# A change to a kernel

A Trainium2 kernel in Tile for eight cores. Each change is traced through the code before it is run; then its result is given, and at the end why.

## The inputs

From the reference program:

~~~python
kernel_name = 'mk_macaron_d1_jaxref_r8_2dfe1f'
_drawn_inputs = setup_float32
def setup_float32(seed: int=0):
    np.random.seed(seed)
    _w = jnp.asarray
    def _L0_attn_setup():
        import jax, jax.numpy as jnp
        import numpy as np
        HEADS = 16
        DIM_HEAD = 64
        SEG = 64
        THETA = 10000.0
        NEG_INF = -1e+30
        def _rotate_half(t):
            t2 = t.reshape(*t.shape[:-1], t.shape[-1] // 2, 2)
            return jnp.stack((-t2[..., 1], t2[..., 0]), axis=-1).reshape(t.shape)
        key = jax.random.key(0)
        ks = jax.random.split(key, 4)
        b, n, d = (2, 512, 128)
        dim_inner = HEADS * DIM_HEAD
        seq = jax.random.normal(ks[0], (b, n, d), dtype=jnp.float32)
        g_norm = jnp.ones((d,), dtype=jnp.float32)
        W_qkv = jax.random.normal(ks[1], (d, 3 * dim_inner), dtype=jnp.float32) * d ** (-0.5)
        W_out = jax.random.normal(ks[2], (dim_inner, d), dtype=jnp.float32) * dim_inner ** (-0.5)
        pm = jax.random.normal(ks[3], (2, HEADS, 16, DIM_HEAD), dtype=jnp.float32) * 0.02
        return {'seq': seq, 'g_norm': g_norm, 'W_qkv': W_qkv, 'W_out': W_out, 'pm': pm}
    _L0_attn_in = _L0_attn_setup()
    def _L0_ffn_setup():
        import jax, jax.numpy as jnp
        import numpy as np
        D_MODEL = 128
        N_EXPERTS = 8
        TOP_K = 2
        HIDDEN = 4 * D_MODEL
        key = jax.random.key(0)
        ks = jax.random.split(key, 6)
        B, S = (2, 256)
        x = jax.random.normal(ks[0], (B, S, D_MODEL), dtype=jnp.float32)
        shared_w1 = jax.random.normal(ks[1], (HIDDEN, D_MODEL), dtype=jnp.float32) * 0.02
        shared_w2 = jax.random.normal(ks[2], (D_MODEL, HIDDEN), dtype=jnp.float32) * 0.02
        experts_w1 = jax.random.normal(ks[3], (N_EXPERTS, HIDDEN, D_MODEL), dtype=jnp.float32) * 0.02
        experts_w2 = jax.random.normal(ks[4], (N_EXPERTS, D_MODEL, HIDDEN), dtype=jnp.float32) * 0.02
        gate_w = jax.random.normal(ks[5], (N_EXPERTS, D_MODEL), dtype=jnp.float32) * 0.02
        return {'x': x, 'shared_w1': shared_w1, 'shared_w2': shared_w2, 'experts_w1': experts_w1, 'experts_w2': experts_w2, 'gate_w': gate_w}
    _L0_ffn_in = _L0_ffn_setup()
    _d = {'L0_attn_seq': _L0_attn_in['seq'], 'L0_attn_g_norm': _L0_attn_in['g_norm'], 'L0_attn_W_qkv': _L0_attn_in['W_qkv'], 'L0_attn_W_out': _L0_attn_in['W_out'], 'L0_attn_pm': _L0_attn_in['pm'], 'L0_ffn_shared_w1': _L0_ffn_in['shared_w1'], 'L0_ffn_shared_w2': _L0_ffn_in['shared_w2'], 'L0_ffn_experts_w1': _L0_ffn_in['experts_w1'], 'L0_ffn_experts_w2': _L0_ffn_in['experts_w2'], 'L0_ffn_gate_w': _L0_ffn_in['gate_w']}
    _x0 = _d['L0_attn_seq']
    _d['L0_attn_seq'] = jax.random.normal(jax.random.fold_in(jax.random.key(0), 1), (8, 256, 128), dtype=_x0.dtype)
    del _x0
    return _d
def setup_float32(seed=0):
    import zlib
    import numpy as np
    out = dict(_drawn_inputs(seed))
    spreads = {'L0_attn_g_norm': (1.0, 0.2)}
    factors = {'L0_attn_pm': 31.897}
    for name, (base, spread) in spreads.items():
        noise = np.random.default_rng([zlib.crc32(name.encode()), seed]).standard_normal(out[name].shape)
        drawn = base * np.exp(spread * noise) if base else spread * noise
        out[name] = jnp.asarray(drawn.astype(out[name].dtype))
    for name, factor in factors.items():
        out[name] = (out[name] * factor).astype(out[name].dtype)
    return out
def setup_inputs():
    return {k: jnp.asarray(v).astype(jnp.bfloat16) for k, v in setup_float32(0).items()}
~~~

## The kernel

This version passes the check below.

~~~python
import numpy as np
import ml_dtypes
import concourse.bass as bass
import concourse.tile as tile
from concourse import mybir
BF = mybir.dt.bfloat16
F32 = mybir.dt.float32
AF = mybir.ActivationFunctionType
OP = mybir.AluOpType
AX = mybir.AxisListType
NEG = -1.0e30
BIG = 3.0e38
EPS_LN = 1e-5
EPS_RMS = float(np.finfo(np.float32).eps)
NWARM = 17
EPS_ATT = EPS_RMS * EPS_LN / (1.0 + EPS_RMS)
ALL = [list(range(8))]
def input_shard_spec():
    return {"L0_attn_seq": (("core_a", "core_b", "hbm"), None, None)}
def _consts():
    p = np.arange(128)
    c = p % 32
    t = np.arange(256)
    inv = 1.0 / (np.float32(10000.0) ** (np.arange(0, 64, 2, dtype=np.float32) / np.float32(64)))
    ang = t[None, :].astype(np.float32) * inv[c][:, None]
    cos, sin = np.cos(ang), np.sin(ang)
    i64 = np.arange(64)
    mask = np.where(i64[None, :] <= (p % 64)[:, None], 0.0, NEG)
    maskT = np.zeros((128, 64))
    maskT[64:] = np.where(i64[:, None] <= i64[None, :], 0.0, NEG)
    idd = np.concatenate([np.eye(64)] * 2)
    lsel = np.zeros((128, 4, 2, 64))
    psel = np.zeros((128, 2, 4, 16))
    dlt = np.zeros((128, 4))
    for seg in range(2):
        for h4 in range(4):
            for g in range(4):
                r = 32 * seg + h4 * 4 + g
                lsel[r, h4, seg] = -1.0
                psel[r, seg, h4] = -1.0
                dlt[r, g] = 1.0
    lsel[64:] = np.eye(64)[:, None, None, :]
    rt = np.zeros((128, 4, 64))
    rt[64:] = maskT[64:, None, :]
    hm = np.zeros((128, 8))
    sm = np.zeros((128, 2))
    for r in range(128):
        hm[r, r // 32] = 1.0
        hm[r, 4 + (r // 16) % 4] = 1.0
        sm[r, r // 64] = 1.0
    parts = [("ident", np.eye(128)), ("hm", hm), ("idd", idd), ("dlt", dlt), ("sm", sm), ("mask", mask), ("cos", cos), ("sin", sin),
             ("lsel", lsel.reshape(128, -1)), ("psel", psel.reshape(128, -1)), ("rt", rt.reshape(128, -1)), ("rt1", rt.reshape(128, -1))]
    off, o = {}, 0
    for n, a in parts:
        off[n] = (o, o + a.shape[1])
        o += a.shape[1]
    arr = np.concatenate([a for _, a in parts], axis=1).astype(ml_dtypes.bfloat16)
    return arr, off
def kernel(tc, ins, outs):
    nc = tc.nc
    with tc.tile_pool(name="w", bufs=1) as wp, tc.tile_pool(name="sb", bufs=1) as sb, \
            tc.tile_pool(name="wk", bufs=2) as wk:
        _body(nc, tc, ins, outs, wp, sb, wk)
def _body(nc, tc, ins, outs, wp, sb, wk):
    pp = tc.psum_pool(name="ps", bufs=1)
    ppool = pp.__enter__()
    ps = dict(n=0, h=[], y=[])
    def banks(h=None, y=None, hl="", yl=""):
        ps["h"], ps["y"] = h or ps["h"], y or ps["y"]
        ps["hl"], ps["yl"] = [int(c) for c in hl], [int(c) for c in yl]
    def bank(kind):
        if ps[kind + "l"]:
            return ps[kind + "l"].pop(0)
        ps[kind].append(ps[kind].pop(0))
        return ps[kind][-1]
    banks(hl="020020420420", yl="456" "6745" "67676767453")
    def ptile(shape, dt, b):
        ps["n"] += 1
        return ppool.tile(shape, dt, name=f"ps{ps['n']}", offset=2048 * b)
    def hps():
        return ptile([128, 2, 512], F32, bank("h"))
    def yps(shape=(128, 512), dt=F32):
        return ptile(list(shape), dt, bank("y"))
    arr, off = _consts()
    NA = off["hm"][1]
    cd = nc.inline_tensor(arr, name="kconst")
    xin = ins["L0_attn_seq"][0].rearrange("(c p) d -> p c d", p=128)
    xbf = sb.tile([128, 2, 128], BF, name="xbf")
    nc.sync.dma_start(out=xbf[:], in_=xin)
    warm = wp.tile([128, 256], BF, name="warm")
    nc.vector.memset(warm[:], 0.0)
    tiny = wp.tile([1, 8], F32, name="tiny")
    nc.scalar.activation(tiny[:, 0:1], warm[0:1, 0:1], AF.Silu)
    cst = wp.tile([128, arr.shape[1]], BF, name="cst")
    nc.scalar.dma_start(out=cst[:, 0:NA], in_=cd[:, 0:NA])
    def C(n, rows=slice(0, 128)):
        a, b = off[n]
        return cst[rows, a:b]
    ident = C("ident")
    gw = wp.tile([8, 128], BF, name="gw")
    nc.scalar.dma_start(out=gw[:], in_=ins["L0_ffn_gate_w"][:, :])
    gn = wp.tile([128, 1], BF, name="gn")
    nc.scalar.dma_start(out=gn[:], in_=ins["L0_attn_g_norm"].rearrange("(d o) -> d o", o=1))
    pmk = wp.tile([16, 1024], BF, name="pmk")
    nc.scalar.dma_start(out=pmk[:].rearrange("p (h d) -> p h d", d=64), in_=ins["L0_attn_pm"][0].rearrange("h p d -> p h d"))
    s1n = wp.tile([128, 4, 128], BF, name="s1n")
    nc.scalar.dma_start(out=s1n[:], in_=ins["L0_ffn_shared_w1"].rearrange("(p c) d -> p c d", c=4))
    s2n = wp.tile([128, 512], BF, name="s2n")
    nc.scalar.dma_start(out=s2n[:], in_=ins["L0_ffn_shared_w2"][:, :])
    w1T, w2T = [], []
    w1d = ins["L0_ffn_experts_w1"].rearrange("e h d -> (e h) d")
    w2d = ins["L0_ffn_experts_w2"].rearrange("e d h -> (e d) h")
    pmv = wp.tile([128, 4, 64], BF, name="pmv")
    def pm_loads():
        for s in range(2):
            nc.gpsimd.dma_start(out=pmv[64 * s:64 * s + 64], in_=ins["L0_attn_pm"][1].rearrange("(g h) p d -> (h p) g d", h=4))
    w1t, w2t = [], []
    for lo in range(0, 8, 2):
        w1t.append(wp.tile([128, 1, 1024], BF, name=f"w1_{lo}"))
        w2t.append(wp.tile([128, 4, 256], BF, name=f"w2_{lo}"))
        for r in range(2):
            w1T.append(lambda c, a=w1t[-1], r=r: a[:, 0, r * 512 + c * 128: r * 512 + c * 128 + 128])
            w2T.append(lambda c, b=w2t[-1], r=r: b[:, c, r * 128:(r + 1) * 128])
    for w, k in ((1, 0), (2, 0), (1, 1), (2, 1), (1, 2), (1, 3), (2, 2), (2, 3)):
        if w == 1:
            nc.sync.dma_start_transpose(out=w1t[k][:], in_=w1d[k * 1024:k * 1024 + 1024, :])
        else:
            nc.sync.dma_start_transpose(out=w2t[k][:], in_=w2d[k * 256:k * 256 + 256, :])
    sw1 = wp.tile([128, 4, 128], BF, name="sw1")
    sw2 = wp.tile([128, 4, 128], BF, name="sw2")
    w1T.append(lambda c: sw1[:, c, :])
    w2T.append(lambda c: sw2[:, c, :])
    wq = wp.tile([128, 3072], BF, name="wq")
    nc.sync.dma_start(out=wq[:, 0:2048], in_=ins["L0_attn_W_qkv"][:, 0:2048])
    nc.sync.dma_start(out=cst[:, NA:], in_=cd[:, NA:])
    nc.sync.dma_start(out=wq[:, 2048:3072], in_=ins["L0_attn_W_qkv"][:, 2048:3072])
    wo = wp.tile([128, 8, 128], BF, name="wo")
    nc.sync.dma_start(out=wo[:], in_=ins["L0_attn_W_out"].rearrange("(c p) d -> p c d", p=128))
    mhalf = wp.tile([128, 2], F32, name="mhalf")
    nc.gpsimd.memset(mhalf[:], -0.5)
    mv = wp.tile([128, 2, 8], F32, name="mv")
    nc.gpsimd.memset(mv[:], -BIG)
    lx = wp.tile([128, 2, 16], F32, name="lx")
    nc.gpsimd.memset(lx[:], -BIG)
    lsel, psel = C("lsel").rearrange("p (h j) -> p h j", j=128), C("psel")
    RT = [C(n).rearrange("p (g i) -> p g i", i=64) for n in ("rt", "rt1")]
    m2, vaug = [], []
    for T in range(2):
        c = wp.tile([128, 32], BF, name=f"m2_{T}")
        nc.gpsimd.memset(c[:], 0.0)
        m2.append(c)
        c = wp.tile([128, 16, 65], BF, name=f"vaug{T}")
        nc.gpsimd.memset(c[:, :, 64:65], 1.0)
        vaug.append(c)
    gwT = wp.tile([128, 8], BF, name="gwT")
    def ln_stats(xts, eps):
        n = len(xts)
        mvv = wk.tile([128, 2, 2], F32, name="bnag", tag="bnag")
        sts = []
        for xt in xts:
            st = wk.tile([128, 6], F32, name="bnst", tag="bnst")
            nc.vector.bn_stats(st[:], xt)
            sts.append(st)
        for i in range(n):
            nc.vector.bn_aggr(mvv[:, i], sts[i][:])
        rs = wk.tile([128, 2], F32, name="rs", tag="rs")
        nc.vector.tensor_scalar(mvv[:, 0:n, 1], mvv[:, 0:n, 1], scalar1=eps, scalar2=None, op0=OP.add)
        nc.gpsimd.tensor_tensor(rs[:, 0:n], mvv[:, 0:n, 1], mhalf[:, 0:n], OP.pow)
        return [(mvv[:, i], rs[:, i:i + 1]) for i in range(n)]
    def ln_xn(xt, mr):
        xn = wk.tile([128, 128], BF, name="xn", tag="xn")
        nc.vector.tensor_scalar(xn[:], xt, scalar1=mr[0][:, 0:1], scalar2=mr[1], op0=OP.subtract, op1=OP.mult)
        return xn
    def ln_tr(xn, big=False):
        if big:
            tp = hps()[:, 0, 0:64].bitcast(BF)
        else:
            tp = yps((128, 128), BF)[:]
        nc.tensor.transpose(tp, xn[:], ident)
        return tp
    def ln_evac(dst, tp, scale=None):
        if scale is None:
            nc.vector.tensor_copy(dst, tp)
        else:
            nc.vector.tensor_scalar(dst, tp, scalar1=scale, scalar2=None, op0=OP.mult)
    def gate_pe(xnTs):
        lp = yps()
        for i, x in enumerate(xnTs):
            nc.tensor.matmul(lp[:, i * 8:i * 8 + 8], x, gwT[:], start=True, stop=True, skip_group_check=True)
        return lp
    def gating(lp, Ts):
        n, t0 = len(Ts), Ts[0]
        L = lx[:, t0:t0 + n]
        nc.vector.tensor_copy(L[:, :, 0:8], lp[:, 0:8 * n].rearrange("p (n e) -> p n e", e=8))
        yield
        m8 = wk.tile([128, 2, 8], F32, name="m8", tag="m8")
        for i in range(n):
            nc.vector.max(m8[:, i], L[:, i, 0:8])
        d = wk.tile([128, 2], F32, name="gd", tag="gd")
        nc.gpsimd.tensor_tensor(d[:, 0:n], m8[:, 0:n, 0], m8[:, 0:n, 1], OP.subtract)
        w = wk.tile([128, 2, 8], F32, name="gw2", tag="gw2")
        for i in range(n):
            nc.gpsimd.tensor_scalar(w[:, i], L[:, i, 0:8], scalar1=m8[:, i, 0:1], scalar2=2.0, op0=OP.is_ge, op1=OP.mult)
        nc.gpsimd.tensor_scalar(w[:, 0:n], w[:, 0:n], scalar1=-1.0, scalar2=None, op0=OP.add)
        yield
        nc.vector.tensor_copy(mv[:, t0:t0 + n, 0:2], m8[:, 0:n, 0:2])
        yield
        L2 = wk.tile([128, 2, 16], F32, name="L2", tag="L2")
        for i in range(n):
            nc.vector.match_replace(out=L2[:, i], in_to_replace=mv[:, t0 + i], in_values=L[:, i], imm_value=BIG)
        q = wk.tile([128, 2, 8], F32, name="gq", tag="gq")
        nc.gpsimd.tensor_scalar(q[:, 0:n], L2[:, 0:n, 0:8], scalar1=1.0e38, scalar2=0.25, op0=OP.is_ge, op1=OP.mult)
        nc.gpsimd.tensor_tensor(w[:, 0:n], w[:, 0:n], q[:, 0:n], OP.mult)
        yield
        th = wk.tile([128, 2], F32, name="gp", tag="gp")
        nc.scalar.activation(th[:, 0:n], d[:, 0:n], AF.Tanh, scale=0.5)
        yield
        gt = wk.tile([128, 2, 8], F32, name="gt", tag="gt", bufs=3)
        for i in range(n):
            nc.vector.scalar_tensor_tensor(gt[:, i], w[:, i], th[:, i:i + 1], q[:, i], op0=OP.mult, op1=OP.add)
            gts[Ts[i]] = gt[:, i]
        yield
    def steps(g, n):
        for _ in range(n):
            next(g)
    GROUPS = [(0, 1), (2, 3), (8,), (4, 5), (6, 7)]
    def ffn_h(xnT, es, parts=1):
        n = 4 * len(es)
        hs = wk.tile([128, 8, 128], BF, name="hs", tag="hs", bufs=7)
        if parts == 1:
            hvs = [hps()[:].rearrange("p a (b t) -> p (a b) t", t=128)]
        else:
            b = bank("h")
            hvs = [ptile([128, 4, 128], F32, b + k)[:] for k in range(2)]
        m = n // parts
        for k, hv in enumerate(hvs):
            for i in range(m):
                j = k * m + i
                nc.tensor.matmul(hv[:, i, :], w1T[es[j // 4]](j % 4), xnT, start=True, stop=True)
            nc.scalar.activation(hs[:, k * m:k * m + m], hv[:, 0:m], AF.Silu)
        return hs
    def ffn_y(hs, es, gtf, src, acc, last=None, defer=None, accb=None):
        yp = yps()
        for k, e in enumerate(es):
            for c in range(4):
                nc.tensor.matmul(yp[:, k * 128:(k + 1) * 128], hs[:, k * 4 + c, :], w2T[e](c), start=(k == 0 and c == 0),
                                 stop=True, skip_group_check=True)
        def add(k, e):
            gt = gtf() if callable(gtf) else gtf
            y = yp[:, k * 128:(k + 1) * 128]
            if accb is not None and e % 2:
                if e == 1:
                    nc.vector.tensor_scalar(accb, y, scalar1=gt[:, e:e + 1], scalar2=None, op0=OP.mult)
                else:
                    nc.vector.scalar_tensor_tensor(accb, y, gt[:, e:e + 1], accb, op0=OP.mult, op1=OP.add)
                return
            if accb is not None and e == 8:
                nc.vector.scalar_tensor_tensor(acc, y, 0.5, acc, op0=OP.mult, op1=OP.add)
                nc.vector.tensor_tensor(last, acc, accb, OP.add)
                return
            o = last if (last is not None and e == es[-1]) else acc
            nc.vector.scalar_tensor_tensor(o, y, 0.5 if e == 8 else gt[:, e:e + 1], src if e == 0 else acc, op0=OP.mult, op1=OP.add)
        for k, e in enumerate(es):
            if defer is None:
                add(k, e)
            else:
                defer.append(lambda k=k, e=e: add(k, e))
    hmf = wp.tile([128, 8], F32, name="hmf")
    gnf = wp.tile([128, 1], F32, name="gnf")
    pk = wp.tile([128, 4, 2, 16], BF, name="pk")
    pkb = wp.tile([128, 8, 4, 16], BF, name="pkb")
    pmvb = wp.tile([128, 4, 4, 65], BF, name="pmvb")
    QK = [wp.tile([128, 4, 4, 2, 80], BF, name=f"QK{T}") for T in range(2)]
    pkv = pk[:].rearrange("p g e k -> p (g e) k")
    def consts0():
        pps = yps()
        for g in range(4):
            for e in range(2):
                nc.tensor.matmul(pps[:, (g * 2 + e) * 16:(g * 2 + e) * 16 + 16], pmk[:, g * 256 + e: (g + 1) * 256: 2],
                                 C("ident", slice(0, 16))[:, 0:16], start=True, stop=True)
        nc.vector.tensor_copy(pk[:].rearrange("p a b c -> p (a b c)"), pps[:, 0:128])
        nc.vector.tensor_copy(hmf[:], C("hm"))
    def consts1():
        pm_loads()
        for T in range(2):
            for s in range(2):
                nc.gpsimd.tensor_copy(QK[T][:, :, 2:4, s, 64:80], pk[:])
        for k in range(4):
            nc.gpsimd.tensor_copy(pmvb[:, k, :, 64], hmf[:, 4:8])
    def consts2():
        nc.vector.tensor_scalar(gnf[:], gn[:], scalar1=float((1.0 + EPS_RMS) ** -0.5), scalar2=None, op0=OP.mult)
        for h in range(4):
            nc.vector.tensor_scalar(pkb[:, :, h, :], pkv, scalar1=hmf[:, h:h + 1], scalar2=None, op0=OP.mult)
    def consts3(x, eng):
        eng.tensor_scalar(pmvb[:, :, x, 0:64], pmv[:], scalar1=hmf[:, 4 + x:5 + x], scalar2=None, op0=OP.mult)
    every = [sb.tile([128, 8, 128], BF, name=f"every{T}") for T in range(2)]
    o = outs[0].rearrange("r (c a b) d -> c r a (b d)", c=2, a=16)
    x3, x3b = ([sb.tile([128, 128], F32, name=f"x3{n}_{T}") for T in range(2)] for n in "ab")
    xfT = [sb.tile([128, 128], BF, name=f"xfT_{T}") for T in range(2)]
    yo = [sb.tile([128, 128], BF, name=f"yo{T}") for T in range(2)]
    xaT = [sb.tile([128, 128], BF, name=f"xaT{T}") for T in range(2)]
    x2 = [sb.tile([128, 128], F32, name=f"x2_{T}") for T in range(2)]
    st8 = [dict() for _ in range(2)]
    def qk_pe(T, u, split=False):
        if split:
            hvs = [yps()[:].rearrange("p (b t) -> p b t", t=128) for _ in range(2)]
        else:
            hp = hps()
            hvs = [hp[:, k].rearrange("p (b t) -> p b t", t=128) for k in range(2)]
        qs = wk.tile([128, 8, 128], BF, name="qs", tag="qs", bufs=3)
        st8[T]["qs", u] = qs
        for w in range(2):
            ra = wk.tile([128, 8, 128], BF, name=f"r{w}", tag=f"r{w}")
            st8[T]["r", u, w] = ra
        for k in range(2):
            g = 2 * u + k
            for j, (base, e) in enumerate(((0, 0), (0, 1), (1024, 0), (1024, 1))):
                nc.tensor.matmul(hvs[k][:, j, :], wq[:, base + g * 256 + e: base + (g + 1) * 256: 2], xaT[T][:], start=True, stop=True)
            if split:
                nc.scalar.copy(qs[:, 4 * k:4 * k + 4], hvs[k])
        if not split:
            nc.scalar.copy(qs[:], hp[:].rearrange("p a (b t) -> p (a b) t", t=128))
    def rope_mul(T, u, w, eng=None, part=(0, 8)):
        a, b = part
        cs = C(("cos", "sin")[w])[:, T * 128:(T + 1) * 128].unsqueeze(1).to_broadcast([128, b - a, 128])
        (eng or nc.vector).tensor_tensor(st8[T]["r", u, w][:, a:b], st8[T]["qs", u][:, a:b], cs, OP.mult)
    def rope_add(T, u, w, eng):
        dst = QK[T][:, 2 * u:2 * u + 2].rearrange("p g j s k -> p (g j) s k")[:, :, :, 0:64]
        a, b = (st8[T]["r", u, i][:].rearrange("p j (s k) -> p j s k", k=64) for i in range(2))
        eng.tensor_tensor(dst[:, w::2], a[:, w::2], b[:, 1 - w::2], OP.add if w else OP.subtract)
    def v_pe(T):
        for n in range(2):
            yp = yps()
            nc.tensor.matmul(yp[:], xaT[T][:], wq[:, 2048 + n * 512: 2048 + (n + 1) * 512], start=True, stop=True)
            nc.scalar.copy(vaug[T][:, 8 * n:8 * n + 8, 0:64], yp[:].rearrange("p (b d) -> p b d", d=64))
    def hd(pair, h4):
        return pair[h4 // 2][:, h4 % 2]
    def s_mask(T):
        pr = [hps(), hps()]
        st8[T]["s"] = pr
        for h4 in range(4):
            Sv = hd(pr, h4)[:, 0:320].rearrange("p (g k) -> p g k", k=80)
            nc.tensor.matmul(Sv[:, :, 0:64], ident, C("mask").unsqueeze(1).to_broadcast([128, 4, 64]), start=True, stop=True, skip_group_check=True)
    def s_main(T, u):
        pr = st8[T]["s"]
        for g in (2 * u, 2 * u + 1):
            for e in range(2):
                for h4 in range(4):
                    r = slice(32 * h4, 32 * h4 + 32)
                    Sv = hd(pr, h4)[:, 0:320].rearrange("p (g k) -> p g k", k=80)
                    for s in range(2):
                        nc.tensor.matmul(Sv[s * 64:s * 64 + 64, g, :], QK[T][r, g, e, s, 0:64], QK[T][r, g, 2 + e, s, :],
                                         start=False, stop=True, skip_group_check=True, tile_position=(32 * h4, 64 * s))
    def s_max(T, i):
        nc.vector.tensor_reduce(m2[T][:, 8 * i:8 * i + 8], st8[T]["s"][i][:, :, 0:320].rearrange("p a (g k) -> p a g k", k=80), AX.X, OP.max)
    def m_t(T):
        mt = yps()
        for s in range(2):
            nc.tensor.matmul(mt[32 * s:32 * s + 32, 0:64], m2[T][64 * s:64 * s + 64], C("idd")[64 * s:64 * s + 64], start=True, stop=True,
                             skip_group_check=True, tile_position=(64 * s, 32 * s))
        nc.vector.tensor_tensor(RT[T][0:64], mt[0:64, 0:64].unsqueeze(1).to_broadcast([64, 4, 64]),
                                C("dlt", slice(0, 64)).unsqueeze(2).to_broadcast([64, 4, 64]), OP.mult)
    def st_pk(T):
        avt = yps()
        st8[T]["ta"] = avt
        for g in range(4):
            for e in range(2):
                for s in range(2):
                    nc.tensor.matmul(avt[64 * s:64 * s + 64, g * 64:(g + 1) * 64], pkb[:, 2 * g + e].rearrange("p a b -> p (a b)"), QK[T][:, g, e, s, 0:64],
                                     start=(g == 0 and e == 0), stop=True, skip_group_check=True, tile_position=(0, 64 * s))
    def st_main(T, i):
        hp = hps()
        st8[T]["t", i] = hp
        for g in range(4):
            for e in range(2):
                for k in range(2):
                    r = slice(64 * i + 32 * k, 64 * i + 32 * k + 32)
                    for s in range(2):
                        nc.tensor.matmul(hp[s * 64:s * 64 + 64, k, g * 64:(g + 1) * 64], QK[T][r, g, 2 + e, s, 0:64], QK[T][r, g, e, s, 0:64],
                                         start=(g == 0 and e == 0), stop=True, skip_group_check=True, tile_position=(64 * i + 32 * k, 64 * s))
    def st_sub(T):
        nc.tensor.matmul(st8[T]["ta"][:, 0:256], psel, RT[T], start=False, stop=True, skip_group_check=True)
        for h4 in range(4):
            nc.tensor.matmul(st8[T]["t", h4 // 2][:, h4 % 2, 0:256], lsel[:, h4], RT[T], start=False, stop=True, skip_group_check=True)
    def exps(T):
        ex = wk.tile([128, 4, 256], BF, name="at", tag="at")
        apm = wk.tile([128, 256], BF, name="apm", tag="apm")
        nc.scalar.activation(apm[:], st8[T]["ta"][:, 0:256], AF.Exp, scale=0.125)
        for k in range(2):
            for i in range(2):
                nc.scalar.activation(ex[:, 2 * i:2 * i + 2, k * 128:k * 128 + 128], st8[T]["t", i][:, :, k * 128:k * 128 + 128], AF.Exp, scale=0.125)
        st8[T]["e"] = (ex, apm)
    def av_pe(T, i):
        ex, apm = st8[T]["e"]
        hp = hps()
        st8[T]["av", i] = hp
        for k in range(2):
            g = 2 * i + k
            for s in range(2):
                nc.tensor.matmul(hp[s * 64:s * 64 + 64, k, 0:260], apm[64 * s:64 * s + 64, g * 64:(g + 1) * 64],
                                 pmvb[64 * s:64 * s + 64, g].rearrange("p a b -> p (a b)"), start=True, stop=True,
                                 skip_group_check=True, tile_position=(64 * s, 64 * s))
        for k in range(2):
            g = 2 * i + k
            for h4 in range(4):
                for s in range(2):
                    nc.tensor.matmul(hp[s * 64:s * 64 + 64, k, h4 * 65:(h4 + 1) * 65], ex[s * 64:s * 64 + 64, h4, g * 64:(g + 1) * 64],
                                     vaug[T][s * 64:s * 64 + 64, 4 * g + h4, :], start=False, stop=True,
                                     skip_group_check=True, tile_position=(64 * s, 64 * s))
    def o_norm(T, gp):
        O = wk.tile([128, 8, 64], BF, name="O", tag="O", bufs=4)
        st8[T]["O", gp] = O
        v4 = st8[T]["av", gp][:, :, 0:260].rearrange("p a (h d) -> p a h d", d=65)
        rc = wk.tile([128, 2, 4], F32, name="rc", tag="rc")
        nc.vector.reciprocal(rc[:], v4[:, :, :, 64])
        nc.vector.tensor_tensor(O[:].rearrange("p (a h) d -> p a h d", h=4), v4[:, :, :, 0:64],
                                rc[:].unsqueeze(3).to_broadcast([128, 2, 4, 64]), OP.mult)
    def o_t(T, hf, eng=None):
        tp = yps((128, 4, 128), BF)
        ot = wk.tile([128, 4, 128], BF, name="ot", tag="ot", bufs=4)
        st8[T]["ot", hf] = ot
        Of = st8[T]["O", hf][:].rearrange("p g d -> p (g d)")
        for c in range(4):
            nc.tensor.transpose(tp[:, c, :], Of[:, c * 128:(c + 1) * 128], ident)
        if eng is None:
            nc.scalar.copy(ot[:], tp[:])
        else:
            eng.tensor_copy(ot[:], tp[:])
    def w_out(T, half):
        if half == 0:
            st8[T]["wp"] = yps()
        for c in range(4 * half, 4 * half + 4):
            nc.tensor.matmul(st8[T]["wp"][:, 0:128], st8[T]["ot", half][:, c % 4, :], wo[:, c, :], start=(c == 0), stop=(c == 7))
    def fill(n, w=256, dst=None, st=False):
        if dst is None:
            st = True
            dst = yps()[:, 0:w]
        for _ in range(n):
            nc.tensor.matmul(dst, warm[:, 0:128], warm[:, 0:w], start=st, stop=True, skip_group_check=True)
    E = mybir.EngineType
    gts = [None, None]
    x1 = [sb.tile([128, 128], F32, name=f"x1_{T}") for T in range(2)]
    xnT = [sb.tile([128, 128], BF, name=f"xnT_{T}") for T in range(2)]
    with tc.manual_schedule(engines={E.PE, E.Activation, E.DVE, E.Pool}):
        fill(16)
        mr = [ln_stats([xbf[:, T, :]], EPS_LN)[0] for T in range(2)]
        hq = [[], []]
        dfr = []
        def y1(T, k, defer=False):
            ffn_y(*hq[T][k], gts[T], xbf[:, T, :], x1[T][:], defer=dfr if defer else None)
        def h1(T, k):
            hq[T].append((ffn_h(xnT[T][:], GROUPS[k]), GROUPS[k]))
        gps = yps()
        nc.tensor.matmul(gps[:, 0:8], gw[:, :], C("ident", slice(0, 8))[:, 0:8], start=True, stop=True)
        xn = ln_xn(xbf[:, 0, :], mr[0])
        tp = ln_tr(xn, True)
        nc.vector.tensor_copy(gwT[:], gps[:, 0:8])
        ln_evac(xnT[0][:], tp)
        fill(4, 128)
        xn = ln_xn(xbf[:, 1, :], mr[1])
        h1(0, 0)
        ln_evac(xnT[1][:], ln_tr(xn, True))
        consts0()
        lps = gate_pe([xnT[T][:] for T in range(2)])
        ga = gating(lps, [0, 1])
        steps(ga, 3)
        h1(1, 0)
        swp = []
        for nat in (lambda c: s1n[:, c, :], lambda c: s2n[:, c::4]):
            tp = yps((128, 4, 128), BF)
            for c in range(4):
                nc.tensor.transpose(tp[:, c, :], nat(c), ident)
            swp.append(tp)
        nc.vector.tensor_copy(sw1[:], swp[0][:])
        steps(ga, 2)
        nc.vector.tensor_copy(sw2[:], swp[1][:])
        steps(ga, 1)
        h1(0, 1)
        h1(1, 1)
        y1(0, 0)
        h1(0, 2)
        y1(1, 0)
        h1(0, 3)
        y1(0, 1)
        consts1()
        consts2()
        h1(0, 4)
        h1(1, 2)
        y1(0, 2)
        y1(0, 3)
        h1(1, 3)
        y1(0, 4)
        mr0, = ln_stats([x1[0][:]], EPS_ATT)
        h1(1, 4)
        nc.scalar.activation(tiny[:, 1:2], hq[1][4][0][0:1, 7, 0:1], AF.Exp)
        y1(1, 1)
        y1(1, 2)
        xn0 = ln_xn(x1[0][:], mr0)
        dfr = []
        y1(1, 3, True)
        y1(1, 4, True)
        tp0 = ln_tr(xn0)
        dfr[0]()
        ln_evac(xaT[0][:], tp0, gnf[:, 0:1])
        for f in dfr[1:]:
            f()
        banks(hl="0042220" "4206" "20" "46" "0202020202", yl="67" "67" "2" "7" "6" "67" "4" "5" "6" "4" "7" "2" "4" "5" "6" "7" "4" "5" "6" "7" "4" "7" "5",
              h=[2, 0], y=[6, 7, 4, 5])
        mvv = wk.tile([128, 2, 2], F32, name="bnag", tag="bnag")
        st = wk.tile([128, 6], F32, name="bnst", tag="bnst")
        rs = wk.tile([128, 2], F32, name="rs", tag="rs")
        nc.vector.bn_stats(st[:], x1[1][:])
        qk_pe(0, 0, split=True)
        qk_pe(0, 1)
        v_pe(0)
        spare = ptile([128, 256], F32, 3)
        fill(2, dst=spare[:], st=True)
        s_mask(0)
        rope_mul(0, 0, 0, part=(0, 4))
        nc.vector.bn_aggr(mvv[:, 0], st[:])
        rope_mul(0, 0, 1, part=(0, 4))
        nc.vector.tensor_scalar(mvv[:, 0:1, 1], mvv[:, 0:1, 1], scalar1=EPS_ATT, scalar2=None, op0=OP.add)
        nc.gpsimd.tensor_tensor(rs[:, 0:1], mvv[:, 0:1, 1], mhalf[:, 0:1], OP.pow)
        rope_mul(0, 0, 0, part=(4, 8))
        rope_mul(0, 0, 1, part=(4, 8))
        xn1 = ln_xn(x1[1][:], (mvv[:, 0], rs[:, 0:1]))
        fill(2, dst=spare[:], st=True)
        tp1 = ln_tr(xn1)
        fill(3, dst=spare[:], st=True)
        nc.scalar.activation(xaT[1][:], tp1, AF.Copy, scale=gnf[:, 0:1])
        rope_add(0, 0, 0, nc.gpsimd)
        rope_add(0, 0, 1, nc.vector)
        qk_pe(1, 0)
        rope_mul(0, 1, 0)
        rope_mul(0, 1, 1)
        rope_mul(1, 0, 1, eng=nc.gpsimd)
        rope_add(0, 1, 0, nc.vector)
        rope_add(0, 1, 1, nc.vector)
        rope_mul(1, 0, 0)
        s_main(0, 0)
        fill(3, 192, dst=st8[0]["s"][0][:, 0, 320:512])
        s_main(0, 1)
        qk_pe(1, 1)
        st_pk(0)
        rope_add(1, 0, 0, nc.gpsimd)
        rope_add(1, 0, 1, nc.gpsimd)
        s_max(0, 0)
        s_max(0, 1)
        for k in range(4):
            consts3(k, nc.vector)
        st_main(0, 0)
        m_t(0)
        st_main(0, 1)
        st_sub(0)
        exps(0)
        rope_mul(1, 1, 0)
        rope_mul(1, 1, 1)
        rope_add(1, 1, 1, nc.vector)
        rope_add(1, 1, 0, nc.vector)
        v_pe(1)
        av_pe(0, 0)
        s_mask(1)
        s_main(1, 0)
        s_main(1, 1)
        o_norm(0, 0)
        av_pe(0, 1)
        s_max(1, 0)
        o_t(0, 0)
        o_norm(0, 1)
        s_max(1, 1)
        st_main(1, 0)
        st_pk(1)
        o_t(0, 1)
        w_out(0, 0)
        m_t(1)
        st_main(1, 1)
        w_out(0, 1)
        st_sub(1)
        nc.vector.tensor_tensor(x2[0][:], st8[0]["wp"][:, 0:128], x1[0][:], OP.add)
        exps(1)
        nc.scalar.activation(tiny[:, 2:3], st8[1]["e"][0][0:1, 3, 255:256], AF.Silu)
        mr0, = ln_stats([x2[0][:]], EPS_LN)
        xn0 = ln_xn(x2[0][:], mr0)
        ccm = tc.collective(replica_groups=ALL, shared_outs=[every[0][:], every[1][:]], sems=2)
        cc = ccm.__enter__()
        hq = [[], []]
        LATE = [(0, 1), (2, 3), (4, 5), (6, 7), (8,)]
        def h2(T, k, parts=1):
            hq[T].append((ffn_h(xfT[T][:], LATE[k], parts), LATE[k]))
        def y2(T, k, defer=None):
            ffn_y(*hq[T][k], lambda: gts[T], x2[T][:], x3[T][:], last=yo[T][:] if k == 4 else None, defer=defer, accb=x3b[T][:])
        dy = []
        def flush(n=100):
            for f in dy[:n]:
                f()
            del dy[:n]
        av_pe(1, 0)
        av_pe(1, 1)
        tp0 = ln_tr(xn0)
        ln_evac(xfT[0][:], tp0)
        o_norm(1, 0)
        h2(0, 0, 2)
        o_norm(1, 1)
        h2(0, 1)
        o_t(1, 0, nc.vector)
        o_t(1, 1, nc.vector)
        lp = gate_pe([xfT[0][:]])
        ga = gating(lp, [0])
        steps(ga, 3)
        h2(0, 2)
        w_out(1, 0)
        steps(ga, 2)
        w_out(1, 1)
        nc.vector.tensor_tensor(x2[1][:], st8[1]["wp"][:, 0:128], x1[1][:], OP.add)
        mr1, = ln_stats([x2[1][:]], EPS_LN)
        steps(ga, 1)
        h2(0, 3)
        y2(0, 0, dy)
        h2(0, 4)
        flush(2)
        xn1 = ln_xn(x2[1][:], mr1)
        y2(0, 1, dy)
        flush(1)
        y2(0, 2, dy)
        tp1 = ln_tr(xn1)
        ln_evac(xfT[1][:], tp1)
        y2(0, 3, dy)
        lp = gate_pe([xfT[1][:]])
        h2(1, 0, 2)
        ga = gating(lp, [1])
        for _ in range(4):
            steps(ga, 1)
            flush(1)
        steps(ga, 1)
        h2(1, 1)
        flush(1)
        steps(ga, 1)
        flush()
        y2(0, 4)
        inc0 = cc.remote_dma_broadcast_einops(every[0][:], yo[0][:], remote_sem=cc.sems[0], repeat="R (a b) f -> S (R a) b f", sizes=dict(a=16))
        h2(1, 2)
        y2(1, 0)
        h2(1, 3)
        y2(1, 1)
        h2(1, 4)
        y2(1, 2)
        y2(1, 3)
        y2(1, 4)
        inc1 = cc.remote_dma_broadcast_einops(every[1][:], yo[1][:], remote_sem=cc.sems[1], repeat="R (a b) f -> S (R a) b f", sizes=dict(a=16))
        cc.wait_inc(cc.sems[0], inc0, acquire=[every[0][:]])
        nc.sync.dma_start(out=o[0], in_=every[0][:].rearrange("q b f -> q (b f)"))
        cc.wait_inc(cc.sems[1], inc1, acquire=[every[1][:]])
        nc.sync.dma_start(out=o[1], in_=every[1][:].rearrange("q b f -> q (b f)"))
        ccm.__exit__(None, None, None)
        pp.__exit__(None, None, None)
~~~

## The check

Each version is built for the chip and then run in the instruction-level simulator with its race detector on. The run must end, and the outputs must be finite and agree with the reference within bounds. A version can fail by a data race, a semaphore race, a deadlock, NaN or inf, wrong values, a read of memory that it has not written, or a refusal by the build. The simulator fills memory that was never written with NaN and refuses most reads of bytes that still belong to an earlier tile. Tile gives a tile its slot at its first write; tiles of one tag take their slots in the order in which the code first writes them, while other ready work may be reordered; a deadlock over slots is found when the kernel is built.

## Change 1, to the kernel above

~~~diff
--- before.py
+++ after.py
@@ -291,8 +291,8 @@
         nc.vector.tensor_scalar(gnf[:], gn[:], scalar1=float((1.0 + EPS_RMS) ** -0.5), scalar2=None, op0=OP.mult)
         for h in range(4):
             nc.vector.tensor_scalar(pkb[:, :, h, :], pkv, scalar1=hmf[:, h:h + 1], scalar2=None, op0=OP.mult)
-    def consts3(x, eng):
-        eng.tensor_scalar(pmvb[:, :, x, 0:64], pmv[:], scalar1=hmf[:, 4 + x:5 + x], scalar2=None, op0=OP.mult)
+    def consts3(x):
+        nc.scalar.activation(pmvb[:, :, x, 0:64], pmv[:], AF.Copy, scale=hmf[:, 4 + x:5 + x])
     every = [sb.tile([128, 8, 128], BF, name=f"every{T}") for T in range(2)]
     o = outs[0].rearrange("r (c a b) d -> c r a (b d)", c=2, a=16)
     x3, x3b = ([sb.tile([128, 128], F32, name=f"x3{n}_{T}") for T in range(2)] for n in "ab")
@@ -494,12 +494,13 @@
         h1(1, 4)
         nc.scalar.activation(tiny[:, 1:2], hq[1][4][0][0:1, 7, 0:1], AF.Exp)
         y1(1, 1)
-        y1(1, 2)
+        dfr = []
+        y1(1, 2, True)
         xn0 = ln_xn(x1[0][:], mr0)
-        dfr = []
         y1(1, 3, True)
         y1(1, 4, True)
         tp0 = ln_tr(xn0)
+        consts3(0)
         dfr[0]()
         ln_evac(xaT[0][:], tp0, gnf[:, 0:1])
         for f in dfr[1:]:
@@ -524,10 +525,11 @@
         rope_mul(0, 0, 0, part=(4, 8))
         rope_mul(0, 0, 1, part=(4, 8))
         xn1 = ln_xn(x1[1][:], (mvv[:, 0], rs[:, 0:1]))
-        fill(2, dst=spare[:], st=True)
         tp1 = ln_tr(xn1)
         fill(3, dst=spare[:], st=True)
         nc.scalar.activation(xaT[1][:], tp1, AF.Copy, scale=gnf[:, 0:1])
+        consts3(1)
+        consts3(2)
         rope_add(0, 0, 0, nc.gpsimd)
         rope_add(0, 0, 1, nc.vector)
         qk_pe(1, 0)
@@ -536,18 +538,18 @@
         rope_mul(1, 0, 1, eng=nc.gpsimd)
         rope_add(0, 1, 0, nc.vector)
         rope_add(0, 1, 1, nc.vector)
-        rope_mul(1, 0, 0)
         s_main(0, 0)
         fill(3, 192, dst=st8[0]["s"][0][:, 0, 320:512])
         s_main(0, 1)
+        consts3(3)
         qk_pe(1, 1)
         st_pk(0)
+        fill(4, dst=st8[0]["ta"][:, 256:512])
         rope_add(1, 0, 0, nc.gpsimd)
         rope_add(1, 0, 1, nc.gpsimd)
         s_max(0, 0)
         s_max(0, 1)
-        for k in range(4):
-            consts3(k, nc.vector)
+        rope_mul(1, 0, 0)
         st_main(0, 0)
         m_t(0)
         st_main(0, 1)
~~~

### Trace

1. The hunks in order.
   - `consts3(x, eng)` becomes `consts3(x)`: a ScalarE `AF.Copy` of `pmv` scaled by `hmf[:, 4+x]` into `pmvb[:, :, x, 0:64]`.
   - `dfr = []` moves above `y1(1, 2, True)`, which is now deferred. This touches `x1[1]` and y banks.
   - `consts3(0)` is added after `tp0 = ln_tr(xn0)`.
   - One `fill(2, dst=spare[:], st=True)` before `tp1` is removed (bank 3).
   - `consts3(1)` and `consts3(2)` follow the `xaT[1]` activation. `consts3(3)` comes before `qk_pe(1, 1)`.
   - `fill(4, dst=st8[0]["ta"][:, 256:512])` is added after `st_pk(0)`.
   - The `consts3` loop on VectorE is removed.
   - `rope_mul(1, 0, 0)` leaves its place before `s_main(0, 0)` and reappears after `s_max(0, 1)`. It touches tag `r0`, which has two slots.

2. `consts3` operands. The input `pmv[:]` is [128,4,64] bf16, the output slice `pmvb[:, :, x, 0:64]` is [128,4,64] bf16 in SBUF, and the scale is an fp32 [128,1] column of `hmf`. The Trainium skill's page "ScalarE: Activation LUTs" gives scale as an immediate or a per-partition pointer operand, and says copy is in every table set as filler. The operands are legal, and no extra table set is forced.

3. Who writes the sources of `consts3(0)`? `hmf` is written in `consts0()` by `nc.vector.tensor_copy(hmf[:], C("hm"))`. `pmv` is written by both halves of `pm_loads()`, called from `consts1()`. Both calls precede `consts3(0)`. Column 64 of `pmvb` is written separately by GpSimd in `consts1()` and does not overlap 0:64. The reader is `av_pe(0, 0)`, which comes after all four calls: x = 0, 1, 2, 3 each occur once. This closes.

4. The deferral. `y1` looks up `dfr` in the enclosing body when called, so the new list is the one used. `GROUPS[2]` is `(8,)`, giving one entry. `y1(1,3)` gives e=4 and 5, and `y1(1,4)` gives 6 and 7. The list is [8, 4, 5, 6, 7]. `dfr[0]()` adds expert 8 and `dfr[1:]` adds the rest, so the order of accumulation into `x1[1]` is the old one. Nothing is dropped or doubled, and each lambda binds its own `yp` through its own call of `ffn_y`.

5. Does holding the `yp` of `y1(1, 2)` longer collide with a bank? The list is `yl="456" "6745" "67676767453"`.
   - Warm-up fill, `gps`, second fill: 4, 5, 6.
   - `consts0`, `gate_pe`, the two `swp` tiles: 6, 7, 4, 5.
   - `y1` in order (0,0), (1,0), (0,1), (0,2), (0,3), (0,4), (1,1), (1,2): 6, 7, 6, 7, 6, 7, 6, 7.
   - Then (1,3), (1,4), `tp0`: 4, 5, 3.

   The held tile is bank 7, with 4, 5 and 3 after it. The next user of bank 7 is the second half of `qk_pe(0, 0, split=True)`. Its matmul needs `xaT[0]`, written by `ln_evac` after `dfr[0]()`. VectorE therefore reads bank 7 without needing that matmul, so there is no cycle.

6. The removed fill. `spare` is still written by the first fill and again by `fill(3, ...)`, and nobody reads it. The y list is not consumed by fills that have a `dst`. No later bank assignment shifts.

7. The new `fill(4, dst=st8[0]["ta"][:, 256:512])`. Here `st` stays False, and `warm` is all zero from its memset. The tile is `yps()` with 512 fp32 columns in bank 7, so 256:512 is in bounds. `st_pk` opens both partition halves with `start=(g == 0 and e == 0)`, which per the skill page "PSUM — Partial Sum Buffer" clears the written bits over the whole bank on the quadrants written. The fill's first matmul then overwrites columns 256:512 with zeros, and later ones add zero. Columns 0:256 keep their data and bits, `st_sub` accumulates there, and `exps` reads only 0:256. This closes.

8. The moved `rope_mul(1, 0, 0)`. It writes `st8[1]["r", 0, 0]` from `st8[1]["qs", 0]`. Is it still ahead of its readers? The order after the change is:
   - `qk_pe(1, 0)`: creates the tiles with `ra = wk.tile(...)` for w = 0 and 1, and writes neither.
   - `rope_mul(1, 0, 1, eng=nc.gpsimd)`: writes `("r", 0, 1)` only.
   - `s_main(0, 0)`, fill, `s_main(0, 1)`, `consts3(3)`, `qk_pe(1, 1)`, `st_pk(0)`, fill.
   - `rope_add(1, 0, 0, nc.gpsimd)` and `rope_add(1, 0, 1, nc.gpsimd)`.
   - `s_max(0, 0)`, `s_max(0, 1)`.
   - `rope_mul(1, 0, 0)`: the first and only write of `("r", 0, 0)` for T = 1.

9. What `rope_add(1, 0, 0)` reads: `a, b = (st8[T]["r", u, i][:]... for i in range(2))`, so `a` is `("r", 0, 0)` and `b` is `("r", 0, 1)`. With w = 0 it uses `a[:, 0::2]` and `b[:, 1::2]`; with w = 1 it uses `a[:, 1::2]` and `b[:, 0::2]`. All eight blocks of `a` are read. Does any other line write that tile first? The other `rope_mul(..., 0)` calls are (0,0) in two parts, (0,1) and (1,1), each into its own tile. None writes the (1,0) cosine tile, so the read precedes the first write.

10. Can scheduling repair it? Dependencies follow the order in which the code traces accesses. A read traced before the only write gets no edge from that write; at best the write waits for the read. The GpSimd order is also fixed in `manual_schedule`. Moreover a tile obtains its slot at its first write, so at the read this tile has none. The two `r0` slots last belonged to the (0,0) and (0,1) tiles of T = 0. Whichever address is used, the bytes are unwritten for this tile or belong to an earlier one.

11. Remaining place: first writes of `r0` stay in the order (0,0), (0,1), (1,0), (1,1), so slot rotation adds no separate fault. `rope_mul(1, 1, 0)` still comes later.

12. Weighing. The ScalarE move, the deferral and the fills all close. The read of T = 1's cosine product by both GpSimd `rope_add` calls, ahead of its only write, is certain on every schedule. Wrong rotated queries and keys would follow if such a read were let through, and a slot stall is conceivable. The forecast is a failure as a read of a tile not yet written.

Verdict before the run: it reads memory that it has not written, or goes out of bounds (chance of passing: 2 in 100).

### Result

The version read memory that it had not written, or went out of bounds.

~~~text
concourse.bass_interp.WorkerFailure: Worker process crashed during simulation: 1 (exit code 1), 2 (exit code 1), 3 (exit code 1), 4 (exit code 1), 5 (exit code 1), 6 (exit code 1), 7 (exit code 1), 8 (exit code 1)
Worker 1 raised RuntimeError: Attempt to read data for sbuf tensor r0_587 (id: 101) accessed memory that's potentially conflicting with
- r0_526 (line 313, id: 94)
(The other workers' errors are in this exception's `raised`, and on stderr.)
~~~

## Trying a fix

Steps 8 to 10 found this fault. `r0_587` is the cosine tile of (1, 0), read by `rope_add(1, 0, 0, nc.gpsimd)` before `rope_mul(1, 0, 0)` writes it. `r0_526` is an earlier tile of tag `r0`, likely that of (0, 0), whose bytes are still in the slot.

~~~diff
--- before.py
+++ after.py
@@ -546,9 +546,9 @@
         st_pk(0)
         fill(4, dst=st8[0]["ta"][:, 256:512])
-        rope_add(1, 0, 0, nc.gpsimd)
-        rope_add(1, 0, 1, nc.gpsimd)
         s_max(0, 0)
         s_max(0, 1)
         rope_mul(1, 0, 0)
+        rope_add(1, 0, 0, nc.gpsimd)
+        rope_add(1, 0, 1, nc.gpsimd)
         st_main(0, 0)
         m_t(0)
~~~

Both `rope_add` calls now follow the write, so they wait for it, and `rope_mul(1, 0, 0)` keeps its place behind `s_max`. GpSimd has no other work between the old and new places, so its order is unchanged. `s_main(1, 0)` and `st_main(1, 0)` read `QK[1]` later. The two `r0` slots rotate as before, and `qs` has three. The remaining risk is a second fault in the ScalarE copies, deferral or fill, all of which traced clean. Chance of passing: 94 in 100.

The patched version passed the check.

The pass confirms that the read ahead of its write was the only fault the check found. The patched version was not run on a chip. The patch cures the fault and keeps every other edit of change 1. The two GpSimd adds now wait for a VectorE instruction that stands behind both `s_max` reductions. By the same rule, putting `rope_mul(1, 0, 0)` directly above the adds at their old place, ahead of `s_max`, would also mend it; that was not run.

## Why change 1 failed

The rule that decides the case is Tile's tracing order: a read traced before a tile's only write gets no edge from that write, and the tile has no slot until that write. The check then refuses bytes that still belong to an earlier tile. Before the change, `rope_mul(1, 0, 0)` stood before `s_main(0, 0)`, ahead of both adds.

By the code, a chip would be harmed too: groups 0 and 1 of `QK[1]` would be built from another tile's cosine products. Not run.

The trace in hindsight. The forecast was right, by the right cause; steps 8 to 10 decided it. The result settles step 10's alternative, "unwritten for this tile or belong to an earlier one": the message reports a conflict with an earlier `r0` tile. The slot stall that step 12 called conceivable was not what the check reported. The patched version keeps the edits that steps 2 to 7 trace and passes, which agrees with those steps, though no run tested any of these edits alone.

To carry over. When a producer line is moved later in a Tile kernel, or a reader earlier, list every reader of its tile and check that each still stands after the writes whose bytes it needs, because a read traced earlier gets no wait on it and may reach the slot's previous tile.
